# A change to a kernel

A Trainium2 kernel in raw Bass. Each change is traced through the code before it is run; then its result is given, and at the end why.

## The kernel

This version passes the check below. Parts that the changes do not touch are left out, as marked.

~~~python
from contextlib import ExitStack
import concourse.bass as bass
from concourse import mybir
ALU = mybir.AluOpType
ACT = mybir.ActivationFunctionType
F32 = mybir.dt.float32
BF16 = mybir.dt.bfloat16
I32 = mybir.dt.int32
AX = mybir.AxisListType.X
DVE = (mybir.EngineType.DVE,)
PE = (mybir.EngineType.PE,)
SP = (mybir.EngineType.SP,)
P = 128
U = 5
# ... lines 15 to 17 left out
def gps_layer(nc, x, src, dst, edge_weight, gnn_W, gnn_b, Wq, Wk, Wv, Wm, W1, W2, g1, b1, g2, b2,
              gate_w, gate_b, ew1, ew2, ew3, out):
    N, C = x.shape
    KC = C // P
    NT = -(-N // P)
# ... lines 23 to 47 stand in the diff
    EH = ew1.shape[2]
    EHC = EH // P
    ETILES = (2 * N + NE * (P - 1)) // P
# ... lines 51 to 58 stand in the diff
    with ExitStack() as ctx:
        def sb(name, shape, dt=F32):
            return ctx.enter_context(nc.sbuf_tensor(name, shape, dt))
        def sem(name):
            return ctx.enter_context(nc.semaphore(name))
        xnT = sb("xnT", [P, KC, NT * P])
        agg = sb("agg", [P, NT, C])
        arena = sb("arena", [P, 2 * GT * C])
        rows = [arena[:, h * GT * C:(h + 1) * GT * C].rearrange("p (t c) -> p t c", c=C) for h in range(2)]
# ... lines 68 to 81 stand in the diff
        w2 = sb("w2", [P, HC, C])
        gw = sb("gw", [P, KC, NE])
# ... lines 84 to 110 stand in the diff
        in_tile = sb("in_tile", [P, CH, GT])
        record = [sb(f"record{k}", [P, CH, FIELDS, GT]) for k in range(2)]
        in_slot = [sb(f"in_slot{k}", [P, CH, P]) for k in range(2)]
# ... lines 114 to 118 left out
        start_i = sb("start_i", [1, 3, CROSS], I32)
        bin_of = [sb(f"bin_of{h}", [1, GT], I32) for h in range(2)]
        cross_row = [sb(f"cross_row{h}", [1, CROSS], I32) for h in range(2)]
# ... lines 122 to 130 stand in the diff
                at[0] = start
            a = arena[:, at[0]:at[0] + slots_ * width].rearrange("p (s c) -> p s c", c=width)
# ... lines 133 to 154 left out
        e_end = at[0] + (WS - 1) * slot_size
        e_x = e_space[:, slot_size:slot_size + WS * C].rearrange("p (s c) -> p s c", c=C)
        assert e_end + NT * P <= 2 * GT * C
# ... lines 158 to 168 stand in the diff
            n = 1
            for s in shape:
# ... lines 171 to 177 left out
        bank = [psum[:, i * 512:(i + 1) * 512] for i in range(8)]
# ... lines 179 to 181 left out
        edges_padded, edges_loaded, weights_loaded, first_weights, zero_pad = sem("edges_padded"), sem("edges_loaded"), sem("weights_loaded"), sem("first_weights"), sem("zero_pad")
        consts_ready, var_ready, std_ready, xn_ready, y_stored = sem("consts_ready"), sem("var_ready"), sem("std_ready"), sem("xn_ready"), [sem(f"y_stored{h}") for h in range(2)]
        x_loaded = [sem(f"x_loaded{i}") for i in range(TURNS)]
        gnn_turned, gnnT_ready = sem("gnn_turned"), sem("gnnT_ready")
        xn_turned, xnT_kept, ky_made, y_kept, k_exp, k_ready = sem("xn_turned"), sem("xnT_kept"), sem("ky_made"), sem("y_kept"), sem("k_exp"), sem("k_ready")
# ... lines 187 to 194 stand in the diff
        ring_mm, ring_n1, ring_n1T, ring_n1T_sb = sem("ring_mm"), sem("ring_n1"), sem("ring_n1T"), sem("ring_n1T_sb")
        ring_h, ring_h_sb, ring_h2, ring_h2_read = sem("ring_h"), sem("ring_h_sb"), sem("ring_h2"), sem("ring_h2_read")
        ring_x1 = sem("ring_x1")
        ring_n3, n3_stored, ring_n3T, ring_n3T_sb, ring_gate, logits_made = sem("ring_n3"), sem("n3_stored"), sem("ring_n3T"), sem("ring_n3T_sb"), sem("ring_gate"), sem("logits_made")
        ring_var = [sem(f"ring_var{n}") for n in range(3)]
        ring_std = [sem(f"ring_std{n}") for n in range(3)]
        logits_neg, exp_ready, choice_counts, choice_prefix, slots_ready = sem("logits_neg"), sem("exp_ready"), sem("choice_counts"), sem("choice_prefix"), sem("slots_ready")
        etiles_made, row_numbers, tile_numbers = sem("etiles_made"), sem("row_numbers"), sem("tile_numbers")
        places_made, tokens_summed, tokens_ready = sem("places_made"), sem("tokens_summed"), sem("tokens_ready")
        e_weights = [sem(f"e_weights{s}") for s in range(WS)]
        e_rows = [sem(f"e_rows{s}") for s in range(WS)]
        e_turned, e_feat, e_h1, e_h2, e_silu, e_hidden, e_out, e_out_sb = (
            sem("e_turned"), sem("e_feat"), sem("e_h1"), sem("e_h2"), sem("e_silu"), sem("e_hidden"), sem("e_out"), sem("e_out_sb"))
        e_added = sem("e_added")
        x1_stored, gates_made, gates_summed, gates_ready, out_written = sem("x1_stored"), sem("gates_made"), sem("gates_summed"), sem("gates_ready"), sem("out_written")
# ... lines 210 to 212 left out
            return t + 1
        def tile_of(a, i, j):
# ... lines 215 to 232 stand in the diff
            sp.sem_inc(n3_stored, 16)
            def load_x(i):
                if i < TURNS - 1:
                    sp.dma_start(agg[:, i * U:(i + 1) * U, :], x_tiles[:, i * U:(i + 1) * U, :]).then_inc(x_loaded[i], 16)
                else:
                    sp.dma_start(agg[:, NT - U:NT - 1, :], x_tiles[:, NT - U:NT - 1, :]).then_inc(x_loaded[i], 16)
                    sp.wait_ge(zero_pad, 1)
                    sp.dma_start(agg[0:LAST, NT - 1, :], x[(NT - 1) * P:N, :]).then_inc(x_loaded[i], 16)
# ... lines 241 to 248 stand in the diff
            for a, b in ((gnn_raw[:, :, :], gnn_W), (wky[:, :, 0:C], Wk), (wv[:, :, :], Wv)):
                sp.dma_start(a, b.rearrange(chunks, p=P)).then_inc(first_weights, 16)
            for a, b in ((bias_row[:, 0, :], b2), (bias_row[:, 1, :], gnn_b)):
                sp.dma_start(a, b.rearrange("(a c) -> a c", a=1).to_broadcast([P, C])).then_inc(biases_loaded, 16)
# ... lines 253 to 257 left out
            for a, b in loads:
                sp.dma_start(a, b).then_inc(weights_loaded, 16)
            with nc.allow_non_contiguous_dma(reason="two short columns"):
                for k in range(KC):
                    sp.dma_start(g1c[:, k:k + 1], g1[k * P:(k + 1) * P].rearrange("(p a) -> p a", a=1)).then_inc(weights_loaded, 16)
                    sp.dma_start(b1c[:, k:k + 1], b1[k * P:(k + 1) * P].rearrange("(p a) -> p a", a=1)).then_inc(weights_loaded, 16)
            y_tiles = y_rows[0:(NT - 1) * P, :].rearrange("(t p) c -> p t c", p=P)
            for i in range(TURNS):
                sp.wait_ge(y_kept, (i + 1) * U)
# ... lines 267 to 288 left out
            def e_owner(q, s):
                return nc.values_load(owner[0:1, :].rearrange("p (a b) -> p a b", b=WS)[:, bass.ds(q, 1), s], engines=SP,
                                   min_val=0, max_val=NE - 1,
                                   skip_runtime_bounds_check_because="it is a minimum with NE - 1 of a count")
# ... lines 293 to 305 left out
            with sp.Fori(1, ETILES // WS) as q:
                for s in range(WS):
# ... lines 308 to 312 left out
                    sp.wait_ge(e_out, n - WS + 3)
# ... lines 314 to 317 left out
            sp.wait_ge(e_added, 16 * ETILES)
            sp.dma_start(out[0:body, :].rearrange("(p t) c -> p (t c)", p=P),
                         sum_rows[0:body, :].rearrange("(p t) c -> p (t c)", p=P)).then_inc(out_written, 16)
            sp.dma_start(out[body:N, :].rearrange(rest).rearrange("(a b) -> a b", a=16),
                         sum_rows[body:N, :].rearrange(rest).rearrange("(a b) -> a b", a=16)).then_inc(out_written, 16)
            sp.wait_ge(out_written, 32)
        @block.scalar
        def _(act):
            for s in (ring_qexp, ring_msgT_sb, ring_n1T_sb, ring_h_sb, ring_n3T_sb, *ring_std):
                act.sem_inc(s, U)
            act.sem_inc(e_silu, 2)
            act.wait_ge(consts_ready, 1)
            def x_roots(i):
                own = slice(i * U, (i + 1) * U)
# ... lines 332 to 344 stand in the diff
                    act.wait_ge(xn_turned, t + 1)
                    act.activation(xnT[:, :, t * P:(t + 1) * P], bank[j][:, 0:C].rearrange("p (k c) -> p k c", k=KC), ACT.Copy)\
# ... lines 347 to 350 left out
            act.activation(wky[:, :, C:2 * C], bank[6][:, :].rearrange("p (k n) -> p k n", k=KC), ACT.Copy).then_inc(gnnT_ready, 1)
            keep_turned(0)
            x_roots(2)
            slot_hot(0, 0)
# ... lines 355 to 362 stand in the diff
                    act.wait_ge(ky_made, t + 1)
                    if i >= 1:
# ... lines 365 to 368 left out
                    act.activation(y_ring[:, (i % 2) * U + j, :], bank[j][:, C:2 * C], ACT.Copy).then_inc(y_kept, 1)
                    act.drain()
                    act.activation(k_neg[:, j, :], k_neg[:, j, :], ACT.Exp, scale=-1.0).then_inc(k_exp, 1)
                if i + 1 < TURNS:
# ... lines 373 to 385 stand in the diff
                act.activation(neg[:, j, :], neg[:, j, :], ACT.Exp).then_inc(ring_qexp, 1)
            def copy_out(i, j, produced, b, to, done):
                act.wait_ge(produced, ready(i * U + j))
                act.nop(nofuse=True)
                act.activation(to, bank[b][:, 0:C], ACT.Copy).then_inc(done, 1)
# ... lines 391 to 396 left out
            def n1_turned(i, j):
                act.wait_ge(ring_n1T, ready(i * U + j))
                act.nop(nofuse=True)
                for k in range(KC):
                    last = act.activation(feat[:, j, k * P:(k + 1) * P], bank[j][:, k * P:(k + 1) * P], ACT.Identity,
                                          scale=g1c[:, k:k + 1], bias=b1c[:, k:k + 1])
# ... lines 403 to 438 left out
            act.activation(logits[:, :, :], logits[:, :, :], ACT.Exp).then_inc(exp_ready, 1)
            for c in range(2):
                act.wait_ge(etiles_made, c + 1)
                act.activation(numbered[:, c, :, 0, :], in_etile[:, c, :, :], ACT.Copy, scale=token[:, 0, 0:1]).then_inc(row_numbers, 1)
            act.preload_act_table(ACT.Silu)
            with act.Fori(0, ETILES // 2) as i:
                for h in range(2):
                    n = 2 * i + h
                    act.wait_ge(e_h1, n + 3)
                    act.wait_ge(e_hidden, n + 1)
                    act.nop(nofuse=True)
# ... lines 450 to 457 stand in the diff
            pool.memset(epsc[:, :], LN_EPS)
            pool.memset(ones[:, :], 1.0)
# ... lines 460 to 462 left out
            pool.memset(valid[:, :], 1.0)
# ... lines 464 to 471 stand in the diff
            pool.affine_select(out=before[:, :], in_=before[:, :], compare_op=ALU.is_gt, fill=0.0, base=0,
                               pattern=[[1, P]], channel_multiplier=-1)
            pool.affine_select(out=after[:, :], in_=after[:, :], compare_op=ALU.is_gt, fill=0.0, base=0,
                               pattern=[[-1, P]], channel_multiplier=1)
            pool.affine_select(out=valid[:, NT - 1:NT], in_=valid[:, NT - 1:NT], compare_op=ALU.is_gt, fill=0.0, base=LAST,
                               pattern=[[0, 1]], channel_multiplier=-1)
# ... lines 478 to 484 stand in the diff
            pool.wait_ge(biases_loaded, 32)
            pool.tensor_tensor(bias_row[:, 0, :], bias_row[:, 0, :], bias_row[:, 1, :], ALU.add)
            for i in range(TURNS):
                own = slice(i * U, (i + 1) * U)
                pool.wait_ge(xn_ready, i + 1)
                pool.tensor_tensor(agg[:, own, :], agg[:, own, :], xn[:, own, :], ALU.add)
# ... lines 491 to 509 stand in the diff
                                   token[:, :, 1].unsqueeze(2).to_broadcast([P, NT, ETILES]), ALU.mult).then_inc(tile_numbers, 1)
            def e_gather(n):
                pool.indirect_dma_start(e_x[:, n % WS, :], None, n3_rows, bass.IndirectOffsetOnAxis(ap=token_of[:, n:n + 1], axis=0))\
                    .then_inc(e_rows[n % WS], 16)
            def e_add(n):
# ... lines 515 to 517 left out
                pool.indirect_dma_start(sum_rows, bass.IndirectOffsetOnAxis(ap=back_at[:, n:n + 1], axis=0), e_y[:, n % 2, :], None,
                                        compute_op=ALU.add).then_inc(e_added, 16)
            pool.wait_ge(tokens_ready, 1)
            pool.wait_ge(n3_stored, 16 + 16 * TURNS + 16)
            for n in range(WS):
                e_gather(n)
            pool.wait_ge(x1_stored, 16 * TURNS + 16)
# ... lines 525 to 531 left out
        def _(pe):
            for s in (ring_q, ring_att, ring_msgT, ring_mm, ring_n1T, ring_h, ring_h2, ring_n3T):
                pe.sem_inc(s, U)
            for s in (e_turned, e_h1, e_h2, e_out):
                pe.sem_inc(s, 2)
# ... lines 537 to 544 left out
                return last
# ... lines 546 to 553 stand in the diff
                pe.matmul(ends_col, count_end, ones[:, 0:1], start=True, stop=True).then_inc(prefix_ready, 1)
# ... lines 555 to 560 stand in the diff
                    last = pe.matmul(in_order, in_slot[k % 2][:, c, :], record[k % 2][:, c, :, :].rearrange("p f t -> p (f t)"),
                                     start=(k == 0 and c == 0), stop=(k == CHUNKS - 1 and c == CH - 1))
                last.then_inc(reordered, 1)
# ... lines 564 to 600 left out
            for i in range(TURNS):
# ... lines 602 to 607 left out
                if i + 1 < TURNS:
                    turn_xn(i + 1)
# ... lines 610 to 655 stand in the diff
                pe.nop(nofuse=True)
# ... lines 657 to 795 left out
            for s in range(WS):
# ... lines 797 to 800 left out
                e_down(q * WS + s, s)
        @block.vector
        def _(dve):
# ... lines 804 to 809 stand in the diff
                dve.wait_ge(x_loaded[i], 16 if i < TURNS - 1 else 32)
                for t in range(i * U, (i + 1) * U):
                    dve.bn_stats(x_stat[:, t, 0:6], agg[:, t, :])
# ... lines 813 to 816 left out
            def x_norm(i):
                dve.wait_ge(std_ready, i + 1)
                own = slice(i * U, (i + 1) * U)
# ... lines 820 to 825 left out
            def count_bins(g):
                dve.tensor_tensor(in_bin[:, :, :], edges_of(bin_f, g).unsqueeze(1).to_broadcast([P, BINS, GE]),
                                  iota[:, 0:BINS].unsqueeze(2).to_broadcast([P, BINS, GE]), ALU.is_equal)
                dve.drain()
                flat = in_bin[:, :, :].rearrange("p b c -> p (b c)")
# ... lines 831 to 836 stand in the diff
                dve.tensor_copy(ends[:, :], ends_col)
                dve.drain()
                dve.tensor_tensor(places, places, in_bin[:, :, :], ALU.mult)
                dve.tensor_scalar(meets[:, :], tile_start[:, :], ends[:, 0:1], None, ALU.is_ge)
                dve.drain()
                with nc.allow_low_precision(reason="each sum is one whole number and zeros"):
                    dve.tensor_reduce(place_i[:, 0, :], places.rearrange("p b c -> p c b"), AX, ALU.add)
                dve.drain()
                dve.tensor_scalar(place_i[:, 1, :], place_i[:, 0, :], 7, None, ALU.arith_shift_right)
                dve.tensor_scalar(place_i[:, 2, :], place_i[:, 0, :], P - 1, None, ALU.bitwise_and)
                dve.drain()
                dve.tensor_scalar(place_f[:, :], place_i[:, 2, :], -1.0, None, ALU.mult).then_inc(places_ready, 1)
            def make_records(g, k):
                own = slice(k * CH, (k + 1) * CH)
                dve.drain()
# ... lines 852 to 871 stand in the diff
                dve.scalar_tensor_tensor(node_in_bin[h][:, :], bins_of_tiles, -float(P), node[h][:, 0:GT], ALU.mult, ALU.add)
                dve.tensor_scalar(start_i[:, 1, :], start_i[:, 0, :], 7, None, ALU.arith_shift_right)
                dve.tensor_scalar(start_i[:, 2, :], start_i[:, 0, :], P - 1, None, ALU.bitwise_and)
                dve.drain()
                dve.tensor_scalar(start_i[:, 2, :], start_i[:, 2, :], 0.0, float(GT), ALU.is_equal, ALU.mult)
                dve.tensor_scalar(cross_row[h][:, :], start_i[:, 1, :], float(GT - 1), None, ALU.min)
                dve.drain()
                dve.tensor_tensor(cross_col[h][:, :], start_i[:, 1, :], start_i[:, 2, :], ALU.max)
                dve.drain().then_inc(list_ready, 1)
            def keys(i):
                for j in range(U):
# ... lines 883 to 886 left out
                    dve.scalar_tensor_tensor(keys_of[:, j, :], bank[j][:, 0:C], 0.0, k_neg[:, j, :], ALU.max, ALU.add).then_inc(k_ready, 1)
            x_stats(0)
            dve.wait_ge(edges_loaded, 96)
# ... lines 890 to 903 left out
            make_records(0, 0)
            make_records(0, 1)
# ... lines 906 to 917 stand in the diff
            make_records(1, 0)
            keys(2)
            make_records(1, 1)
# ... lines 921 to 998 stand in the diff
                        dve.wait_ge(ring_q, ready(i * U + j))
                        dve.nop(nofuse=True)
                        dve.tensor_scalar(neg[:, j, :], bank[j][:, 0:C], 0.0, None, ALU.min).then_inc(ring_qneg, 1)
                    if j >= 2:
# ... lines 1003 to 1005 left out
                        dve.scalar_tensor_tensor(wide[:, t, 0:C], bank[t][:, 0:C], 0.0, neg[:, t, :], ALU.max, ALU.add).then_inc(ring_qelu, 1)
# ... lines 1007 to 1096 left out
            pick, first, total = routing(NT), routing(NT), routing(NT)
# ... lines 1098 to 1276 left out
~~~

## The check

Each version is built for the chip and then run in the instruction-level simulator with its race detector on. The run must end, and the outputs must be finite and agree with the reference within bounds. A version can fail by a data race, a semaphore race, a deadlock, NaN or inf, wrong values, a read of memory that it has not written, or a refusal by the build. The simulator fills memory that was never written with NaN and refuses most reads of bytes that still belong to an earlier tile.

## Change 1, to the kernel above

~~~diff
--- before.py
+++ after.py
@@ -23,25 +23,24 @@
     LAST = N - (NT - 1) * P
     TURNS = NT // U
     E = src.shape[0]
-    NG = 13
-    COLS = -(-E // P)
-    GE = COLS // NG
+    NG = 10
+    GE = -(-E // (P * NG))
+    COLS = GE * NG
+    ALL_COLS = GE * (NG + 2)
+    FULL = E // COLS
+    REST = E - FULL * COLS
     GT = GE
-    LAST_ROW = E - (P - 1) * COLS
     BINS = NT
     CROSS = BINS - 1
-    STEPS = GT + CROSS
     FIELDS = 3
-    CH = 8
+    CH = 7
     CHUNKS = GE // CH
-    GC = 4
-    HOTS = 8
-    LEAD = 4
-    MLOAD = 16
-    PAIRS = CROSS // 2
-    EVICTS = GT + PAIRS
-    RING = 4
-    UNITS = GT // 2 + PAIRS
+    HB = 6
+    ROW_BATCHES = GT // HB
+    BATCHES = (GT + CROSS) // HB
+    UNITS = (GT + CROSS) // 2
+    RING = 6
+    NEVER = -1.0
     HID = W1.shape[1]
     HC = HID // P
     NE = gate_w.shape[1]
@@ -51,8 +50,8 @@
     HD = C // HEADS
     HPC = P // HD
     WS = 4
-    assert NT == U * TURNS and GE * NG == COLS and 0 < LAST_ROW <= COLS and ETILES % WS == 0
-    assert GE % CH == 0 and GT % GC == 0 and GT % MLOAD == 0 and CROSS % 2 == 0 and CROSS <= 32
+    assert NT == U * TURNS and NG % 2 == 0 and FULL < P and ETILES % WS == 0
+    assert GE % CH == 0 and GT % HB == 0 and CROSS % HB == 0 and HB % 2 == 0 and 2 * UNITS % RING == 0
     y_rows = nc.dram_tensor("y_rows", [N, C], F32).ap()
     n3_rows = nc.dram_tensor("n3_rows", [N, C], F32).ap()
     sum_rows = nc.dram_tensor("sum_rows", [N + P, C], F32).ap()
@@ -68,14 +67,14 @@
         xn = arena[:, 0:NT * C].rearrange("p (t c) -> p t c", c=C)
         ident = sb("ident", [P, P])
         iota = sb("iota", [P, P])
-        iota_all = sb("iota_all", [P, NT * P])
         before = sb("before", [P, P])
         after = sb("after", [P, P])
         ones = sb("ones", [P, P])
         valid = sb("valid", [P, NT])
         wq = sb("wq", [P, KC, C])
-        wky = sb("wky", [P, KC, 2 * C])
-        wv = sb("wv", [P, KC, C])
+        early = sb("early", [P, 5 * KC * C])
+        wky = early[:, 0:2 * KC * C].rearrange("p (k c) -> p k c", k=KC)
+        wv, XK, bias_row = (early[:, n * KC * C:(n + 1) * KC * C].rearrange("p (k c) -> p k c", k=KC) for n in (2, 3, 4))
         wm = sb("wm", [P, KC, C])
         gnn_raw = xnT[:, 0, 0:KC * C].rearrange("p (k c) -> p k c", k=KC)
         w1 = sb("w1", [P, 2 * KC, HID])
@@ -84,27 +83,24 @@
         g1c = sb("g1c", [P, KC])
         b1c = sb("b1c", [P, KC])
         g2r = sb("g2r", [P, C])
-        bias_row = sb("bias_row", [P, 2, C])
         gate_row = sb("gate_row", [P, NE])
-        XK = sb("XK", [P, KC, C])
         KV = sb("KV", [P, KC, P + 1])
         KVd = sb("KVd", [P, KC, P + HPC])
         logits = sb("logits", [P, NT, NE])
         slots = sb("slots", [P, 2, NT], I32)
         slot_parts = sb("slot_parts", [P, 2, 2, NT], I32)
         token = sb("token", [P, NT, 2])
-        token_tile = sb("token_tile", [P, ETILES])
-        token_of = sb("token_of", [P, ETILES], I32)
         spare_row = sb("spare_row", [P, 1])
         gates = sb("gates", [P, 2, NT])
         owner = sb("owner", [1, ETILES], I32)
         tiny = sb("tiny", [P, 8, 32])
         epsc = sb("epsc", [P, 1])
-        x_stat = sb("x_stat", [P, NT, 8])
-        x_root = sb("x_root", [P, 2, NT])
+        start_space = logits[:, :, :].rearrange("p t e -> p (t e)")
+        x_stat = start_space[:, 0:8 * NT].rearrange("p (t s) -> p t s", s=8)
+        x_root = start_space[:, 8 * NT:10 * NT].rearrange("p (a t) -> p a t", a=2)
         stat = sb("stat", [P, 3, U, 10])
-        edge_i = sb("edge_i", [P, 2, COLS], I32)
-        edge = sb("edge", [P, FIELDS, COLS])
+        edge_i = sb("edge_i", [P, 2, ALL_COLS], I32)
+        edge = sb("edge", [P, FIELDS, ALL_COLS])
         bin_f = edge_i[:, 1, :].bitcast(F32)
         in_bin = sb("in_bin", [P, BINS, GE])
         count = sb("count", [P, 1 + BINS * GE])
@@ -122,9 +118,12 @@
         cross_col = [sb(f"cross_col{h}", [1, CROSS], I32) for h in range(2)]
         gather_i = [sb(f"gather_i{h}", [P, GT], I32) for h in range(2)]
         node = [sb(f"node{h}", [P, GT + 1]) for h in range(2)]
-        weight = [sb(f"weight{h}", [P, GT + 1]) for h in range(2)]
+        weight = [sb(f"weight{h}", [P, GT]) for h in range(2)]
         node_in_bin = [sb(f"node_in_bin{h}", [P, GT]) for h in range(2)]
-        hot = sb("hot", [P, HOTS, P])
+        cross_bin = sb("cross_bin", [P, CROSS])
+        cross_node = [sb(f"cross_node{h}", [P, CROSS]) for h in range(2)]
+        cross_in_bin = sb("cross_in_bin", [P, CROSS])
+        hot = early[:, 0:2 * HB * P].rearrange("p (b n s) -> p b n s", b=2, n=HB)
         at = [0]
         def ring(width, slots_=U, start=None):
             if start is not None:
@@ -158,11 +157,10 @@
         in_place = arena[:, e_end:e_end + NT * P].bitcast(BF16).rearrange("p (a t s) -> p a t s", a=2, s=P)
         in_etile = e_space[:, 0:NT * ETILES].bitcast(BF16).rearrange("p (a t n) -> p a t n", a=2, n=ETILES)
         numbered = e_space[:, NT * ETILES:3 * NT * ETILES].bitcast(BF16).rearrange("p (a t b n) -> p a t b n", a=2, b=2, n=ETILES)
-        back_at = sb("back_at", [P, ETILES], I32)
-        unused = sb("unused", [P, ETILES])
-        slot_gate = sb("slot_gate", [P, ETILES])
-        gate_rest = sb("gate_rest", [P, 2, NT])
-        gate_piece = sb("gate_piece", [P, 2, 3, NT], BF16)
+        token_tile, unused, slot_gate = (edge[:, 0, n * ETILES:(n + 1) * ETILES] for n in range(3))
+        token_of, back_at = (edge[:, 1, n * ETILES:(n + 1) * ETILES].bitcast(I32) for n in range(2))
+        gate_rest = edge[:, 2, 0:2 * NT].rearrange("p (a t) -> p a t", a=2)
+        gate_piece = edge[:, 2, 2 * NT:5 * NT].bitcast(BF16).rearrange("p (a n t) -> p a n t", a=2, n=3)
         gated = agg[:, :, :].rearrange("p t c -> p (t c)")[:, 0:3 * NT * ETILES].bitcast(BF16).rearrange("p (a t b n) -> p a t b n", a=2, b=3, n=ETILES)
         r_at = [0]
         def routing(*shape, dt=F32):
@@ -187,8 +185,8 @@
         xk_added, xk_ready, kv_made, kvd_ready = sem("xk_added"), sem("xk_ready"), sem("kv_made"), sem("kvd_ready")
         base_ready, biases_loaded = sem("base_ready"), sem("biases_loaded")
         counts_ready, prefix_ready, record_ready, reordered, list_ready = sem("counts_ready"), sem("prefix_ready"), sem("record_ready"), sem("reordered"), sem("list_ready")
-        hot_ready, met, evicted = sem("hot_ready"), sem("met"), sem("evicted")
-        gathered = [[sem(f"gathered{h}_{q}") for q in range(GT // GC)] for h in range(2)]
+        hot_ready, met, evicted, scaled, cross_ready = sem("hot_ready"), sem("met"), sem("evicted"), sem("scaled"), sem("cross_ready")
+        gathered = [[sem(f"gathered{h}_{q}") for q in range(ROW_BATCHES)] for h in range(2)]
         places_ready, slot_hot_ready = sem("places_ready"), sem("slot_hot_ready")
         ring_q, ring_qneg, ring_qexp, ring_qelu = sem("ring_q"), sem("ring_qneg"), sem("ring_qexp"), sem("ring_qelu")
         ring_att, ring_msg, ring_msgT, ring_msgT_sb = sem("ring_att"), sem("ring_msg"), sem("ring_msgT"), sem("ring_msgT_sb")
@@ -215,18 +213,13 @@
             return a[:].rearrange("p (a b) c -> p a b c", b=U)[:, bass.ds(i, 1), j, :].rearrange("p a c -> p (a c)")
         def xnT_of(k, i, j):
             return xnT[:, k, :].rearrange("p (a b c) -> p a b c", b=U, c=P)[:, bass.ds(i, 1), j, :].rearrange("p a c -> p (a c)")
-        def edges_of(a, g, k=None):
-            first = g * GE + (0 if k is None else k * CH)
-            return a[:, first:first + (GE if k is None else CH)]
+        def edges_of(a, g):
+            return a.rearrange("p (g c) -> p g c", c=GE)[:, bass.ds(g, 1), :].rearrange("p g c -> p (g c)")
         count_begin = count[:, 0:BINS * GE].rearrange("p (b c) -> p b c", c=GE)[:, :, 0]
         count_end = count[:, 1:1 + BINS * GE].rearrange("p (b c) -> p b c", c=GE)[:, :, GE - 1]
         x_tiles = x[0:(NT - 1) * P, :].rearrange("(t p) c -> p t c", p=P)
-        def evictions(g, unit):
-            return g * EVICTS + (2 * unit + 2 if unit < GT // 2 else GT + unit - GT // 2 + 1)
-        def evictions_before(g, unit):
-            return evictions(g, unit - RING) if unit >= RING else evictions(g - 1, unit - RING + UNITS)
-        def bank_of(g, unit):
-            return bank[(g * UNITS + unit) % RING]
+        def bank_of(h, unit):
+            return bank[(h * UNITS + unit) % RING]
         block = ctx.enter_context(nc.Block())
         @block.sync
         def _(sp):
@@ -241,8 +234,8 @@
             load_x(0)
             sp.wait_ge(edges_padded, 1)
             for a, b in ((edge_i[:, 0, :], src), (edge_i[:, 1, :], dst), (edge[:, 2, :], edge_weight)):
-                sp.dma_start(a[0:P - 1, :], b[0:(P - 1) * COLS].rearrange("(p c) -> p c", c=COLS)).then_inc(edges_loaded, 16)
-                sp.dma_start(a[P - 1:P, 0:LAST_ROW], b[(P - 1) * COLS:E].rearrange("(p c) -> p c", p=1)).then_inc(edges_loaded, 16)
+                sp.dma_start(a[0:FULL, 0:COLS], b[0:FULL * COLS].rearrange("(p c) -> p c", c=COLS)).then_inc(edges_loaded, 16)
+                sp.dma_start(a[FULL:FULL + 1, 0:REST], b[FULL * COLS:E].rearrange("(p c) -> p c", p=1)).then_inc(edges_loaded, 16)
             for i in range(1, TURNS):
                 load_x(i)
             chunks = "(k p) n -> p k n"
@@ -332,13 +325,31 @@
                 act.wait_ge(var_ready, i + 1)
                 act.activation(x_root[:, 0, own], x_stat[:, own, 7], ACT.Sqrt, bias=epsc[:, 0:1]).then_inc(std_ready, 1)
             def slot_hot(g, k):
-                act.wait_ge(places_ready, g + 1)
-                if g * CHUNKS + k >= 2:
+                if k == 0:
+                    act.wait_ge(places_ready, g + 1)
+                    act.nop(nofuse=True)
+                if k >= 2 or not isinstance(g, int) or g >= 1:
                     act.wait_ge(reordered, g * CHUNKS + k - 1)
+                    act.nop(nofuse=True)
                 for c in range(CH):
                     act.activation(in_slot[k % 2][:, c, :], iota[:, :], ACT.Abs, bias=place_f[:, k * CH + c:k * CH + c + 1])
                 act.drain()
                 act.activation(in_slot[k % 2][:, :, :], in_slot[k % 2][:, :, :], ACT.Relu, scale=-1.0, bias=1.0).then_inc(slot_hot_ready, 1)
+            def scale_rows(times, h, q):
+                act.wait_ge(gathered[h][q], 16 * HB * times)
+                act.nop(nofuse=True)
+                for t in range(q * HB, (q + 1) * HB):
+                    last = act.activation(rows[h][:, t, :], rows[h][:, t, :], ACT.Copy, scale=weight[h][:, t:t + 1])
+                last.then_inc(scaled, 1)
+            def cross_nodes(g, h):
+                act.wait_ge(list_ready, g + 1)
+                act.nop(nofuse=True)
+                _, col_of = nc.values_load_multi_w_load_instructions(
+                    cross_col[h][0:1, :], engines=(mybir.EngineType.Activation,), min_val=0, max_val=GT,
+                    skip_runtime_bounds_check_because="tiles are clipped when the list is made")
+                for b in range(CROSS):
+                    last = act.activation(cross_node[h][:, b:b + 1], node[h][:, bass.ds(col_of[b], 1)], ACT.Copy)
+                last.then_inc(cross_ready, 1)
             def keep_turned(i):
                 for j in range(U):
                     t = i * U + j
@@ -355,8 +366,10 @@
             slot_hot(0, 1)
             x_roots(3)
             slot_hot(0, 2)
+            slot_hot(0, 3)
             x_roots(4)
-            slot_hot(0, 3)
+            slot_hot(0, 4)
+            slot_hot(0, 5)
             for i in range(TURNS):
                 for j in range(U):
                     t = i * U + j
@@ -373,13 +386,36 @@
                     keep_turned(i + 1)
                 if i >= 1:
                     slot_hot(1, i - 1)
+            slot_hot(1, 4)
+            slot_hot(1, 5)
             act.wait_ge(xk_added, NT)
             act.activation(XK[:, :, :], bank[5][:, :].rearrange("p (k c) -> p k c", k=KC), ACT.Copy).then_inc(xk_ready, 1)
-            for g in range(2, NG):
-                for k in range(CHUNKS):
-                    slot_hot(g, k)
+            cross_nodes(0, 0)
+            for q in range(ROW_BATCHES):
+                scale_rows(1, 0, q)
+            def ahead(g, times, h):
+                scale_rows(times, h, 0)
+                cross_nodes(g + 1, h)
+                scale_rows(times, h, 1)
+                scale_rows(times, h, 2)
+                slot_hot(g + 2, 0)
+                scale_rows(times, h, 3)
+                slot_hot(g + 2, 1)
+                scale_rows(times, h, 4)
+                slot_hot(g + 2, 2)
+                scale_rows(times, h, 5)
+                slot_hot(g + 2, 3)
+                scale_rows(times, h, 6)
+                slot_hot(g + 2, 4)
+                slot_hot(g + 2, 5)
+            with act.Fori(0, NG // 2 - 1) as i:
+                ahead(2 * i, i + 1, 1)
+                ahead(2 * i + 1, i + 2, 0)
+            ahead(NG - 2, NG // 2, 1)
+            for k in range(CHUNKS):
+                slot_hot(NG + 1, k)
             act.wait_ge(weights_loaded, 16 * 11)
-            act.wait_ge(evicted, NG * EVICTS)
+            act.wait_ge(evicted, RING + NG * UNITS)
             def q_exp(i, j):
                 act.wait_ge(ring_qneg, ready(i * U + j))
                 act.nop(nofuse=True)
@@ -450,8 +486,8 @@
                     act.activation(e_act[:, h, :], bank[h][:, :], ACT.Silu).then_inc(e_silu, 1)
         @block.gpsimd
         def _(pool):
-            pool.memset(edge_i[96:P, :, LAST_ROW:COLS], 0)
-            pool.memset(edge[96:P, 2, LAST_ROW:COLS], 0.0)
+            pool.memset(edge_i[:, :, :], 0)
+            pool.memset(edge[:, 2, :], 0.0)
             pool.drain().then_inc(edges_padded, 1)
             pool.memset(agg[:, NT - 1, :], 0.0)
             pool.drain().then_inc(zero_pad, 1)
@@ -464,8 +500,7 @@
             pool.memset(KVd[:, :, :], 0.0)
             pool.memset(count[:, 0:1], 0.0)
             for h in range(2):
-                pool.memset(node[h][:, GT:GT + 1], 0.0)
-                pool.memset(weight[h][:, GT:GT + 1], 0.0)
+                pool.memset(node[h][:, GT:GT + 1], NEVER)
             pool.drain()
             pool.affine_select(out=ident[:, :], in_=ident[:, :], compare_op=ALU.not_equal, fill=1.0, base=0,
                                pattern=[[-1, P]], channel_multiplier=1)
@@ -478,7 +513,7 @@
             pool.iota(iota[:, :], [[1, P]], base=0, channel_multiplier=0, allow_small_or_imprecise_dtypes=True)
             pool.iota(tile_start[:, :], [[P, GT]], base=0, channel_multiplier=0, allow_small_or_imprecise_dtypes=True)
             pool.drain().then_inc(consts_ready, 1)
-            pool.iota(iota_all[:, :], [[1, NT * P]], base=0, channel_multiplier=0, allow_small_or_imprecise_dtypes=True)
+            pool.iota(cross_bin[:, :], [[P, CROSS]], base=P, channel_multiplier=0, allow_small_or_imprecise_dtypes=True)
             pool.iota(token[:, :, 0], [[0, NT]], base=0, channel_multiplier=1, allow_small_or_imprecise_dtypes=True)
             pool.iota(token[:, :, 1], [[1, NT]], base=1, channel_multiplier=0, allow_small_or_imprecise_dtypes=True)
             pool.iota(spare_row[:, :], [[0, 1]], base=N + P, channel_multiplier=1, allow_small_or_imprecise_dtypes=True)
@@ -491,19 +526,20 @@
                 pool.drain()
                 pool.tensor_tensor(agg[:, own, :], agg[:, own, :], bias_row[:, 0, :].unsqueeze(1).to_broadcast([P, U, C]), ALU.add)
             pool.drain().then_inc(base_ready, 1)
-            def gather(g):
-                h = g % 2
+            def gather(g, h):
                 pool.wait_ge(list_ready, g + 1)
-                if g >= 2:
-                    pool.wait_ge(met, (g - 1) * STEPS)
+                pool.nop(nofuse=True)
                 for t in range(GT):
                     pool.indirect_dma_start(rows[h][:, t, :], None, y_rows,
-                                            bass.IndirectOffsetOnAxis(ap=gather_i[h][:, t:t + 1], axis=0)).then_inc(gathered[h][t // GC], 16)
+                                            bass.IndirectOffsetOnAxis(ap=gather_i[h][:, t:t + 1], axis=0)).then_inc(gathered[h][t // HB], 16)
             pool.wait_ge(xk_added, NT)
             pool.wait_ge(y_stored[0], 64)
             pool.wait_ge(y_stored[1], 32)
-            for g in range(NG):
-                gather(g)
+            gather(0, 0)
+            gather(1, 1)
+            with pool.Fori(0, NG // 2 - 1) as i:
+                for h in range(2):
+                    gather(2 * i + h + 2, h)
             for c in range(2):
                 pool.wait_ge(etiles_made, c + 1)
                 pool.tensor_tensor(numbered[:, c, :, 1, :], in_etile[:, c, :, :],
@@ -546,8 +582,10 @@
             pe.wait_ge(consts_ready, 1)
             def prefix(g):
                 pe.wait_ge(counts_ready, g + 1)
-                if g >= 1:
+                pe.nop(nofuse=True)
+                if not isinstance(g, int) or g >= 1:
                     pe.wait_ge(list_ready, g)
+                    pe.nop(nofuse=True)
                 pe.matmul(cross_before, before[:, :], count_end, start=True, stop=False)
                 pe.matmul(cross_before, after[:, :], count_begin, start=False, stop=True)
                 pe.matmul(ends_row, ones[:, 0:1], count_end, start=True, stop=True)
@@ -555,6 +593,7 @@
             def reorder(g, k):
                 pe.wait_ge(record_ready, g * CHUNKS + k + 1)
                 pe.wait_ge(slot_hot_ready, g * CHUNKS + k + 1)
+                pe.nop(nofuse=True)
                 if k == 0:
                     pe.matmul(bins_of_tiles, ones[0:BINS, :], meets[:, :], start=True, stop=True)
                 for c in range(CH):
@@ -610,46 +649,43 @@
                 sum_xk(i)
                 if i >= 1:
                     reorder(1, i - 1)
+            reorder(1, 4)
+            reorder(1, 5)
             pe.wait_ge(xk_ready, 1)
             for m in range(KC):
                 for k in range(KC):
                     last = pe.matmul(bank[6][:, (m + 1) * P:(m + 2) * P], XK[:, k, m * P:(m + 1) * P], wv[:, k, m * P:(m + 1) * P],
                                      start=(k == 0), stop=(k == KC - 1))
             last.then_inc(kv_made, 1)
-            def add_up(g):
-                h = g % 2
-                pe.wait_ge(list_ready, g + 1)
-                for t in range(GT):
-                    n = g * STEPS + t
-                    if t % GC == 0:
-                        pe.wait_ge(gathered[h][t // GC], 16 * GC * (g // 2 + 1))
-                    pe.wait_ge(hot_ready, n + 1)
-                    if t % 2 == 0 and g * UNITS + t // 2 >= RING:
-                        pe.wait_ge(evicted, evictions_before(g, t // 2))
-                    pe.matmul(bank_of(g, t // 2)[:, (t % 2) * C:(t % 2 + 1) * C], hot[:, n % HOTS, :], rows[h][:, t, :],
-                              start=True, stop=True).then_inc(met, 1)
-                    if g + 2 < NG and t == 12:
+            def add_up(g, h):
+                for b in range(BATCHES):
+                    if b == ROW_BATCHES:
+                        _, row_of = nc.values_load_multi_w_load_instructions(
+                            cross_row[h][0:1, :], engines=PE, min_val=0, max_val=GT - 1,
+                            skip_runtime_bounds_check_because="tiles are clipped when the list is made")
+                    pe.wait_ge(hot_ready, g * BATCHES + b + 1)
+                    if b < ROW_BATCHES:
+                        pe.wait_ge(scaled, g * ROW_BATCHES + b + 1)
+                    for n in range(HB):
+                        step = b * HB + n
+                        if n % 2 == 0:
+                            pe.wait_ge(evicted, g * UNITS + step // 2 + 1)
+                            pe.nop(nofuse=True)
+                        of_tile = (rows[h][:, step, :] if step < GT else
+                                   rows[h][:, bass.ds(row_of[step - GT], 1), :].rearrange("p t c -> p (t c)"))
+                        last = pe.matmul(bank_of(h, step // 2)[:, (n % 2) * C:(n % 2 + 1) * C], hot[:, (h * BATCHES + b) % 2, n, :], of_tile,
+                                         start=True, stop=True)
+                        if n % 2 == 1:
+                            last.then_inc(met, 1)
+                    if b == 2:
                         prefix(g + 2)
-                    if g + 2 < NG and t == 28:
-                        reorder(g + 2, 0)
-                _, row_of = nc.values_load_multi_w_load_instructions(
-                    cross_row[h][0:1, :], engines=PE, min_val=0, max_val=GT - 1,
-                    skip_runtime_bounds_check_because="tiles are clipped when the list is made")
-                for b in range(CROSS):
-                    n = g * STEPS + GT + b
-                    unit = GT // 2 + b // 2
-                    pe.wait_ge(hot_ready, n + 1)
-                    if b % 2 == 0:
-                        pe.wait_ge(evicted, evictions_before(g, unit))
-                    pe.matmul(bank_of(g, unit)[:, (b % 2) * C:(b % 2 + 1) * C], hot[:, n % HOTS, :],
-                              rows[h][:, bass.ds(row_of[b], 1), :].rearrange("p t c -> p (t c)"),
-                              start=True, stop=True).then_inc(met, 1)
-                    if g + 2 < NG and b in (2, 10, 18):
-                        reorder(g + 2, (b + 6) // 8)
-            for g in range(NG):
-                add_up(g)
+                    if b >= 5:
+                        reorder(g + 2, b - 5)
+            with pe.Fori(0, NG // 2) as i:
+                for h in range(2):
+                    add_up(2 * i + h, h)
             pe.wait_ge(weights_loaded, 16 * 11)
-            pe.wait_ge(evicted, NG * EVICTS)
+            pe.wait_ge(evicted, RING + NG * UNITS)
             pe.wait_ge(kvd_ready, 1)
             def query(i, j):
                 pe.wait_ge(ring_h2_read, free(i * U + j))
@@ -804,6 +840,7 @@
             for s in (ring_qneg, ring_qelu, ring_msg, ring_n1, ring_h2_read, ring_x1, ring_n3, *ring_var):
                 dve.sem_inc(s, U)
             dve.sem_inc(logits_made, 1)
+            dve.sem_inc(evicted, RING)
             for s in (e_feat, e_hidden, e_out_sb):
                 dve.sem_inc(s, 2)
             def x_stats(i):
@@ -831,6 +868,7 @@
                 dve.tensor_tensor_scan(count[:, 1:1 + BINS * GE], flat, flat, 0.0, ALU.add, ALU.max).then_inc(counts_ready, 1)
             def find_places(g):
                 dve.wait_ge(prefix_ready, g + 1)
+                dve.nop(nofuse=True)
                 places = count[:, 1:1 + BINS * GE].rearrange("p (b c) -> p b c", c=GE)
                 dve.scalar_tensor_tensor(places, cross_before.unsqueeze(2).to_broadcast([P, BINS, GE]), -1.0, places,
                                          ALU.add, ALU.add)
@@ -852,20 +890,20 @@
                 dve.tensor_tensor(in_tile[:, :, :], place_i[:, 1, own].unsqueeze(2).to_broadcast([P, CH, GT]),
                                   iota[:, 0:GT].unsqueeze(1).to_broadcast([P, CH, GT]), ALU.is_equal)
                 dve.drain()
-                if g * CHUNKS + k >= 2:
+                if k >= 2 or not isinstance(g, int) or g >= 1:
                     dve.wait_ge(reordered, g * CHUNKS + k - 1)
-                for f in range(FIELDS):
-                    last = dve.tensor_tensor(record[k % 2][:, :, f, :], in_tile[:, :, :],
-                                             edges_of(edge[:, f, :], g, k).unsqueeze(2).to_broadcast([P, CH, GT]), ALU.mult)
-                last.then_inc(record_ready, 1)
-            def make_list(g):
-                h = g % 2
+                    dve.nop(nofuse=True)
+                fields = edge[:, :, :].rearrange("p f (g c) -> p f g c", c=GE)[:, :, bass.ds(g, 1), own].rearrange("p f g c -> p (g c) f")
+                dve.tensor_tensor(record[k % 2][:, :, :, :], in_tile[:, :, :].unsqueeze(2).to_broadcast([P, CH, FIELDS, GT]),
+                                  fields.unsqueeze(3).to_broadcast([P, CH, FIELDS, GT]), ALU.mult).then_inc(record_ready, 1)
+            def make_list(g, h):
                 field = [in_order[:, f * GT:(f + 1) * GT] for f in range(FIELDS)]
                 dve.wait_ge(reordered, (g + 1) * CHUNKS)
+                dve.nop(nofuse=True)
                 dve.drain()
                 dve.tensor_copy(gather_i[h][:, :], field[1])
                 dve.tensor_copy(node[h][:, 0:GT], field[0])
-                dve.tensor_copy(weight[h][:, 0:GT], field[2])
+                dve.tensor_copy(weight[h][:, :], field[2])
                 dve.tensor_copy(bin_of[h][:, :], bins_of_tiles[0:1, :])
                 dve.tensor_copy(start_i[:, 0, :], ends_row[:, 0:CROSS])
                 dve.drain()
@@ -906,12 +944,14 @@
             x_stats(3)
             x_norm(2)
             make_records(0, 2)
+            make_records(0, 3)
             x_stats(4)
             x_norm(3)
-            make_records(0, 3)
+            make_records(0, 4)
+            make_records(0, 5)
             x_norm(4)
             keys(0)
-            make_list(0)
+            make_list(0, 0)
             count_bins(1)
             keys(1)
             find_places(1)
@@ -921,78 +961,72 @@
             make_records(1, 2)
             keys(3)
             make_records(1, 3)
+            make_records(1, 4)
             keys(4)
-            make_list(1)
-            def hot_row(g, t):
-                n = g * STEPS + t
-                dve.tensor_scalar(hot[:, n % HOTS, :], iota[:, :], node_in_bin[g % 2][:, t:t + 1], weight[g % 2][:, t:t + 1],
-                                  ALU.is_equal, ALU.mult).then_inc(hot_ready, 1)
-            def hot_cross(g, b, col):
-                n = g * STEPS + GT + b
-                dve.tensor_scalar(hot[:, n % HOTS, :], iota_all[:, (b + 1) * P:(b + 2) * P], node[g % 2][:, bass.ds(col, 1)],
-                                  weight[g % 2][:, bass.ds(col, 1)], ALU.is_equal, ALU.mult).then_inc(hot_ready, 1)
-            def evict_row(g, t, its_bin):
-                own = agg[:, bass.ds(its_bin, 1), :].rearrange("p t c -> p (t c)")
-                dve.wait_ge(met, g * STEPS + (t | 1) + 1)
-                dve.wait_ge(evicted, g * EVICTS + t)
-                dve.tensor_tensor(own, bank_of(g, t // 2)[:, (t % 2) * C:(t % 2 + 1) * C], own, ALU.add).then_inc(evicted, 1)
-            def evict_pair(g, a):
-                own = agg[:, 2 * a + 1:2 * a + 3, :].rearrange("p t c -> p (t c)")
-                dve.wait_ge(met, g * STEPS + GT + 2 * a + 2)
-                dve.wait_ge(evicted, g * EVICTS + GT + a)
-                dve.tensor_tensor(own, bank_of(g, GT // 2 + a), own, ALU.add).then_inc(evicted, 1)
-            def add_up(g):
-                h = g % 2
-                if g == 0:
-                    for t in range(LEAD):
-                        hot_row(g, t)
-                for t in range(GT):
-                    if t % MLOAD == 0:
-                        _, its_bin = nc.values_load_multi_w_load_instructions(
-                            bin_of[h][0:1, t:t + MLOAD], engines=DVE, min_val=0, max_val=BINS - 1,
+            make_records(1, 5)
+            make_list(1, 1)
+            def hot_batch(h, b):
+                into = hot[:, (h * BATCHES + b) % 2, :, :]
+                if b < ROW_BATCHES:
+                    nodes = node_in_bin[h][:, b * HB:(b + 1) * HB]
+                else:
+                    nodes = cross_in_bin[:, (b - ROW_BATCHES) * HB:(b - ROW_BATCHES + 1) * HB]
+                dve.tensor_tensor(into, iota[:, :].unsqueeze(1).to_broadcast([P, HB, P]), nodes.unsqueeze(2).to_broadcast([P, HB, P]),
+                                  ALU.is_equal).then_inc(hot_ready, 1)
+            def add_up(g, h):
+                for b in range(BATCHES):
+                    if b in (0, 4):
+                        first_tile = b * HB
+                        _, bin_at = nc.values_load_multi_w_load_instructions(
+                            bin_of[h][0:1, first_tile:min(first_tile + 4 * HB, GT)], engines=DVE, min_val=0, max_val=BINS - 1,
                             skip_runtime_bounds_check_because="a tile's first edge lies in a bin")
-                    if t == GT - LEAD:
-                        _, col_of = nc.values_load_multi_w_load_instructions(
-                            cross_col[h][0:1, :], engines=DVE, min_val=0, max_val=GT,
-                            skip_runtime_bounds_check_because="tiles are clipped when the list is made")
-                    if t + LEAD < GT:
-                        hot_row(g, t + LEAD)
+                    if b + 1 == ROW_BATCHES:
+                        dve.wait_ge(cross_ready, g + 1)
+                        dve.nop(nofuse=True)
+                        dve.tensor_tensor(cross_in_bin[:, :], cross_node[h][:, :], cross_bin[:, :], ALU.subtract)
+                        dve.drain()
+                    if b + 1 < BATCHES:
+                        hot_batch(h, b + 1)
                     else:
-                        hot_cross(g, t + LEAD - GT, col_of[t + LEAD - GT])
-                    evict_row(g, t, its_bin[t % MLOAD])
-                    if g + 2 < NG:
-                        if t == 2:
-                            count_bins(g + 2)
-                        if t == 16:
-                            find_places(g + 2)
-                        if t in (22, 26):
-                            make_records(g + 2, (t - 22) // 4)
-                for b in range(CROSS):
-                    if b + LEAD < CROSS:
-                        hot_cross(g, b + LEAD, col_of[b + LEAD])
-                    elif g + 1 < NG:
-                        hot_row(g + 1, b + LEAD - CROSS)
-                    if b % 2 == 1:
-                        evict_pair(g, b // 2)
-                    if g + 2 < NG and b in (3, 11):
-                        make_records(g + 2, 2 + b // 8)
-                if g + 2 < NG:
-                    make_list(g + 2)
+                        hot_batch(1 - h, 0)
+                    for unit in range(b * HB // 2, (b + 1) * HB // 2):
+                        dve.wait_ge(met, g * UNITS + unit + 1)
+                        dve.nop(nofuse=True)
+                        if unit < GT // 2:
+                            for n in range(2):
+                                own = agg[:, bass.ds(bin_at[2 * unit + n - first_tile], 1), :].rearrange("p t c -> p (t c)")
+                                last = dve.tensor_tensor(own, bank_of(h, unit)[:, n * C:(n + 1) * C], own, ALU.add)
+                                if n == 0:
+                                    dve.drain()
+                        else:
+                            first = 2 * unit - GT + 1
+                            own = agg[:, first:first + 2, :].rearrange("p t c -> p (t c)")
+                            last = dve.tensor_tensor(own, bank_of(h, unit), own, ALU.add)
+                        last.then_inc(evicted, 1)
+                        dve.drain()
+                    if b == 0:
+                        count_bins(g + 2)
+                    if b == 3:
+                        find_places(g + 2)
+                    if 4 <= b < 4 + CHUNKS:
+                        make_records(g + 2, b - 4)
+                make_list(g + 2, h)
             dve.wait_ge(base_ready, 1)
-            for g in range(NG):
-                add_up(g)
-                if g == 0:
-                    dve.wait_ge(kv_made, 1)
-                    for m in range(KC):
-                        dve.tensor_scalar(KV[:, m, 0:P], bank[6][:, (m + 1) * P:(m + 2) * P], 1.0 / N, None, ALU.mult)
-                        dve.tensor_copy(KV[:, m, P:P + 1], bank[6][:, m:m + 1])
-                    dve.drain()
-                    for a in range(HPC):
-                        own = slice(a * HD, (a + 1) * HD)
-                        dve.tensor_copy(KVd[own, :, a * HD:(a + 1) * HD], KV[own, :, a * HD:(a + 1) * HD])
-                        dve.tensor_copy(KVd[own, :, P + a:P + a + 1], KV[own, :, P:P + 1])
-                    dve.drain().then_inc(kvd_ready, 1)
-            dve.drain()
+            dve.wait_ge(kv_made, 1)
+            dve.drain()
+            hot_batch(0, 0)
+            with dve.Fori(0, NG // 2) as i:
+                for h in range(2):
+                    add_up(2 * i + h, h)
+            for m in range(KC):
+                dve.tensor_scalar(KV[:, m, 0:P], bank[6][:, (m + 1) * P:(m + 2) * P], 1.0 / N, None, ALU.mult)
+                dve.tensor_copy(KV[:, m, P:P + 1], bank[6][:, m:m + 1])
+            dve.drain()
+            for a in range(HPC):
+                own = slice(a * HD, (a + 1) * HD)
+                dve.tensor_copy(KVd[own, :, a * HD:(a + 1) * HD], KV[own, :, a * HD:(a + 1) * HD])
+                dve.tensor_copy(KVd[own, :, P + a:P + a + 1], KV[own, :, P:P + 1])
+            dve.drain().then_inc(kvd_ready, 1)
             def queries(i):
                 for j in range(U + 2):
                     if j < U:
~~~

### Trace

1. The hunks in order.
 - Constants: NG, GE, COLS, ALL_COLS, CH=7, HB=6, RING=6.
 - Buffers: `early` joins wky, wv, XK and bias_row. `iota_all` goes. x_stat and x_root move into `logits`. Edge buffers widen. `cross_*` appear, and `hot` aliases `early`. token_tile and others move into `edge`.
 - Semaphores: `scaled` and `cross_ready` are added, `gathered` is per 6 tiles.
 - Helpers: `edges_of` with `ds`, `bank_of(h, unit)`.
 - SP: the edge load is reshaped.
 - ACT: `scale_rows`, `cross_nodes`, `ahead` in a loop.
 - Pool: memsets, `cross_bin`, looped `gather` without its wait on `met`.
 - PE: looped `add_up` in batches, and two more reorders.
 - DVE: `evicted` preset to 6, one-instruction records, `hot_batch`, looped `add_up`, KV work moved after the loop.

2. Sizes. The old asserts (GE a multiple of 16, 13·GE = ceil(E/128)) and the new ones (GE a multiple of 42) agree for old GE=32, so E is in 53121..53248. The next fit, 64 and 84, would need a 172 KB arena if C=256. C is 256 and KC is 2, from `bank[..][:, C:2 * C]` and the 512-wide bank. New GE=42, COLS=420, ALL_COLS=504, FULL=126, REST=201..328. NT=25, CROSS=24, ROW_BATCHES=7, BATCHES=11, UNITS=33, CHUNKS=6. 66 % 6 = 0, so the asserts on these hold.

3. Edge load. Rows 0..125 receive 420 columns, row 126 receives REST, and the rest keeps the zeros of `pool.memset(edge_i[:, :, :], 0)`, ordered by `edges_padded`. Six DMAs give 96, as `dve.wait_ge(edges_loaded, 96)` asks. Groups 10 and 11 are zeros. The conversion lines 890-903 are left out.

4. Does `hot` overwrite live weights? `early` has 2560 columns: wky 0:1024, wv 1024:1536, XK 1536:2048, bias_row 2048:2560. `hot` covers 0:1536. The first write follows `dve.wait_ge(kv_made, 1)`; kv_made rides on PE's last matmul that reads wv, after every ky matmul, and TensorE matmuls complete in program order per the Trainium skill's TensorE page. XK and bias_row lie outside.

5. PSUM ring. PE waits `evicted >= 33g+unit+1`, with 6 preset. Global unit 6 needs 7, so unit 0 is evicted: bank 0 is free. Unit 32 of g=0 uses bank 2, unit 0 of g=1 uses 33%6=3, and g=2 starts at 66%6=0. The final total 6+330 matches the wait `RING + NG * UNITS`. Banks 4 and 5 are newly used: bank 4 was read by keys(4), before the first `hot_ready`; bank 5 by ACT before `xk_ready`, which PE waits for. The small prefix tensors' bank is in lines 179-181, left out.

6. Both halves of a unit share a bank. `met` is incremented on the odd matmul only, DVE waits for it, and `last.then_inc(evicted, 1)` follows the drained first half. Two tiles with the same bin are separated by `if n == 0: dve.drain()`, so the read-modify-write of agg is ordered.

7. `hot` has two buffers, index (11h+b)%2. DVE writes b+1 in its step b, having waited in step b-1 for the three units of b-1, which read that buffer. At b=10 it writes batch 0 of 1-h (index 0 for g=0→1: 11%2=1, and batch 9 used 1). For g=9 the extra batch reads node_in_bin[0] made for g=10, which exists.

8. Removed wait: `pool.wait_ge(met, (g - 1) * STEPS)`. Could gather(2) overwrite rows[0] under PE? It waits list_ready ≥ 3; make_list(2, 0) closes DVE's add_up(0), after met ≥ 33. Every matmul of g=0 is done. gather_i, weight and node of that half are covered too: met implies scaled, scaled implies gathered, and cross_ready was awaited at b=6.

9. ACT counts. scale_rows(1,0,·) covers g=0; `ahead(2i, i+1, 1)` covers 2i+1 and `ahead(2i+1, i+2, 0)` covers 2i+2 for i=0..3; ahead(8, 5, 1) covers 9. Gathers run 0..9. The waits 96·times match six gathers per batch. `scaled` ends at 70, and PE's last demand is 9·7+7=70. cross_nodes runs for 0..9, and slot_hot reaches groups 10 and 11.

10. Is there a cycle in a middle trip? PE after batch 2 waits counts_ready, made by DVE at b=0. DVE at b=3 waits prefix_ready. ACT meanwhile scales g+1, whose list closed add_up(g-1), then waits places_ready from DVE b=3. Record k is made at DVE b=4+k; PE reorders k after batch 5+k, whose hot batch DVE issued at the start of step 4+k. slot_hot k waits for reorder k-2, at PE batch 3+k. make_list waits for reorder 5, after batch 10. No cycle.

11. Early phase. make_records(0,3) now precedes x_norm(3) and waits reordered ≥ 2; slot_hot(0,1) precedes x_roots(3) on ACT. x_roots(4) needs x_stats(4), which DVE reaches after make_records(0,3). make_records(1,4) waits 9, reorder(1,2) at PE turn 3, after sum_xk(3); keys(3) is already issued. make_records(1,5) waits 10, reorder(1,3) at turn 4, after keys(4). PE's group-0 reorders are in lines 602-607, left out, so their count of six cannot be read.

12. Values. Weights move from `hot` to the rows; cross matmuls read the same scaled rows, after PE has waited all seven `scaled` steps. A clipped column GT gives node -1, minus 128(b+1), never in 0..127. Unit 21 evicts to bins 1,2 and unit 32 to 23,24. bin_at loads 24, then 18 values; index 2·unit+n-24 ends at 17.

13. Operand shapes. The record write has three free dims, [7,3,42], on each operand, fitting the three-dim tensor_tensor form if the partition is counted apart. The evict adds take one PSUM input. Column-sized `ds` slices stay in range.

14. Late aliases. token_tile and its neighbours need 3·ETILES ≤ 504; `gated` already needs about 85 or less. edge is last read by make_records(11,5), in the loop, and routing follows it through logits. x_stat and x_root need 25·NE ≥ 250; NE is not printed. bank[6] is read after the loop; no printed loop matmul names it.

15. Space. The arena grows by 20480 B, edges, counts and records by about 5 KB; iota_all (12800 B), old hot (4096 B) and the moved buffers offset most. HID, NE and several allocations are hidden, so no total can be formed.

16. Weighing. No printed line gives a fault. The riskiest new access is `hot` over wky and wv, closed by `dve.wait_ge(kv_made, 1)`; next, the gather without its `met` wait, closed by list_ready. What remains is SBUF space and hidden lines. The forecast is a pass.

Verdict before the run: it passes the check (chance of passing: 80 in 100).

### Result

The version passed the check. It also gave the right result on a Trainium2 chip.

## Why change 1 passed

A near version failed with a data race:

~~~text
RaceCondition: Serialization hazard (Pool instruction with Q7 core 0 writing SBUF partitions 96-111 then Pool instruction with Q7 core 6 writing SBUF partitions 96-111): the earlier instruction is Pool instruction #6 and engine Pool is only synchronized with Pool instructions through #4 when the current instruction issues; two Q7 cores both reading, or both writing, the same 16 SBUF partitions at the same time can corrupt data and hang the Pool engine (seen on trn2 hardware). Make the Pool engine wait for the earlier instruction's completion before it issues the current one.
Earlier instruction:
[cut]
~~~

From that version to this one (the hunks that bear on the fault; 6 others are left out):

~~~diff
--- before.py
+++ after.py
@@ -487,8 +487,6 @@
         @block.gpsimd
         def _(pool):
-            pool.memset(edge_i[96:P, :, 0:COLS], 0)
-            pool.memset(edge[96:P, 2, 0:COLS], 0.0)
-            pool.memset(edge_i[:, :, COLS:ALL_COLS], 0)
-            pool.memset(edge[:, 2, COLS:ALL_COLS], 0.0)
+            pool.memset(edge_i[:, :, :], 0)
+            pool.memset(edge[:, 2, :], 0.0)
             pool.drain().then_inc(edges_padded, 1)
             pool.memset(agg[:, NT - 1, :], 0.0)
~~~

The place most easily broken is the opening of the Pool stream: consecutive memsets with nothing between them. The version writes

`pool.memset(edge_i[:, :, :], 0)`
`pool.memset(edge[:, 2, :], 0.0)`

Both operands start at partition 0, so partitions 96-111 belong to core 6 in each and no other core writes them. `pool.drain().then_inc(edges_padded, 1)` then stands before the next Pool work and the edge loads.

The near version began with `edge_i[96:P, :, 0:COLS]` and `edge[96:P, 2, 0:COLS]`, then `edge_i[:, :, COLS:ALL_COLS]`, with no drain between. Cores are counted from the operand's start partition, so core 0 writes 96-111 in the first two and core 6 in the third. That is the pair of cores in the message. Earlier instruction #6 is likely one of the memsets that start at 96 and the later one likely the first that starts at 0; the operands are cut. Their columns are disjoint, so the hazard concerns the 16 partitions, not shared bytes.

That rule comes from the message. The Trainium skill's GPSIMD page adds that consecutive Pool instructions are no barrier between cores.

The kernel before the change also had memsets from 96, but its drain stood between them and `pool.memset(agg[:, NT - 1, :], 0.0)`.

The trace in hindsight. The forecast was right. One figure in it is false: step 7 gives index 0 for the batch written at b=10 for g=0→1, but batch 0 of h=1 has index 11%2=1, as its own arithmetic shows. The conclusion stands, because batch 9 used that same buffer and DVE had waited for its units at b=9. The printed ordering was decided by steps 4 to 10, whose counts recompute: 6+330 evictions, 70 scaled batches, `hot` over columns 0 to 1535 behind kv_made. Step 3 quoted `pool.memset(edge_i[:, :, :], 0)` but used it only for values and for order against the loads; it did not ask which Q7 cores write which partitions in consecutive Pool memsets, the risk the near version met. The result settles for this run the doubts left open: the group 0 reorder count of step 11 (left-out lines), NE and ETILES in step 14, and the space total in step 15.

To carry over. When a change adds or splits Pool instructions with no drain or wait between them, compare the start partitions of their operands: different starts can put two Q7 cores on the same 16 partitions even where the columns are disjoint.
